# A change to a kernel

A Trainium2 kernel in raw Bass. Each change is traced through the code before it is run; then its result is given, and at the end why.

## The inputs

From the reference program:

~~~python
kernel_name = 'mk_vit_tower_cls_d1_tok_img768_r4_6aee12'
~~~

The reference program's inputs, by name, type and shape:

~~~text
x: float32 [64, 3, 224, 224]
cls_tok: float32 [1, 1, 192]
L0_tok_ln1_g: float32 [768]
L0_tok_ln1_b: float32 [768]
L0_tok_W_proj: float32 [768, 192]
L0_tok_b_proj: float32 [192]
L0_tok_ln2_g: float32 [192]
L0_tok_ln2_b: float32 [192]
L0_tok_pos_embedding: float32 [1, 197, 192]
L0_tok_cls_token: float32 [1, 1, 192]
L0_attn_qkv_w: float32 [2304, 192]
L0_attn_proj_w: float32 [192, 768]
L0_attn_proj_b: float32 [192]
L0_attn_tab_kv: float32 [30, 64]
L0_attn_tab_kh: float32 [30, 64]
L0_attn_tab_vv: float32 [30, 64]
L0_attn_tab_vh: float32 [30, 64]
L0_ffn_w_fc_sh: float32 [192, 192]
L0_ffn_w_proj_sh: float32 [192, 192]
L0_ffn_w1: float32 [8, 192, 192]
L0_ffn_w2: float32 [8, 192, 192]
L0_ffn_router_w: float32 [8, 192]
L0_ffn_balance_bias: float32 [8]
~~~

## The kernel

This version passes the check below. Parts that the changes do not touch are left out, as marked.

~~~python
import numpy as np
import concourse.bass as bass
from concourse import mybir
from contextlib import ExitStack
fp32 = mybir.dt.float32
ALU = mybir.AluOpType
ACT = mybir.ActivationFunctionType
AX = mybir.AxisListType
B, CH, IMG, PATCH = 64, 3, 224, 16
SIDE = IMG // PATCH
NTOK = SIDE * SIDE + 2
DIM = 192
# ... lines 13 to 15 left out
EXPERTS = 8
EPS = 1e-5
# ... lines 18 to 20 left out
GT = GB * NTOK
HALF = NTOK // 2
TILES = 2 * GB
PRIMED = 1
C0, C1 = 128, DIM - 128
class Steps:
    def __init__(self, eng, sem, base=0):
        self.eng, self.sem, self.base, self.n = eng, sem, base, 0
    def did(self, ins):
        ins.then_inc(self.sem, 1)
        self.n += 1
    def settle(self):
        self.eng.wait_ge(self.sem, self.base + self.n)
    def settle_apart(self, passed):
        self.settle()
        self.eng.sem_inc(passed, 1)
class Memory:
    def __init__(self, nc, ctx, stage):
        self.nc, self.ctx, self.stage = nc, ctx, stage
    def sb(self, name, shape, dt=fp32):
        return self.ctx.enter_context(self.nc.sbuf_tensor(f"{self.stage}_{name}", shape, dt))
    def bank(self, name):
        return self.ctx.enter_context(self.nc.psum_tensor(f"{self.stage}_{name}", [128, 512], fp32))
    def sem(self, name):
        return self.ctx.enter_context(self.nc.semaphore(f"{self.stage}_{name}"))
def view(ap, dims, offset=0):
    return bass.AP(tensor=ap.tensor, offset=ap.offset + offset, ap=[list(ap.ap[0])] + [list(d) for d in dims])
def make_identity(pool, nc, ident, sem):
    nc.gpsimd.memset(ident[:, :], 0.0).then_inc(sem, 1)
    pool.wait_ge(sem, 1)
    nc.gpsimd.affine_select(out=ident[:, :], in_=ident[:, :], compare_op=ALU.not_equal, fill=1.0, base=0,
                            pattern=[[-1, 128]], channel_multiplier=1).then_inc(sem, 1)
def tokens_stage(nc, x, cls_tok, ln1_g, ln1_b, w_proj, b_proj, ln2_g, ln2_b, pos, cls_token, hidden0):
    P = GB * SIDE
    KC = PDIM // 128
    XROW = PATCH * IMG
    with ExitStack() as ctx:
# ... lines 58 to 67 left out
        eps = m.sb("eps", [128, 1])
# ... lines 69 to 72 left out
        rows = m.sb("rows", [P, 2, SIDE, DIM])
# ... lines 74 to 76 left out
        t_bank = [[m.bank(f"t{v}{i}") for i in range(2)] for v in range(2)]
        y_bank = [m.bank(f"y{v}") for v in range(2)]
        pixels_in = [m.sem(f"pixels_in{s}") for s in range(2)]
        consts_in, ident_made = m.sem("consts_in"), m.sem("ident_made")
        bias_full, w_scaled = m.sem("bias_full"), m.sem("w_scaled")
        dve_step, pool_step, passed = m.sem("dve_step"), m.sem("pool_step"), m.sem("passed")
        mv1_made, sd1_made, shift1_made = m.sem("mv1_made"), m.sem("sd1_made"), m.sem("shift1_made")
        mv2_made, sd2_made, y_made = m.sem("mv2_made"), m.sem("sd2_made"), m.sem("y_made")
        normed_made, turned, patchT_made, projected = (m.sem("normed_made"), m.sem("turned"), m.sem("patchT_made"),
                                                       m.sem("projected"))
        rows_normed, rows_made = m.sem("rows_normed"), m.sem("rows_made")
        rows_out = [m.sem(f"rows_out{s}") for s in range(2)]
        b1x_made, cls_made, cls_out, posb_made = m.sem("b1x_made"), m.sem("cls_made"), m.sem("cls_out"), m.sem("posb_made")
# ... lines 90 to 92 left out
        with nc.Block() as block:
            @block.sync
            def _(sp):
                for s in (*rows_out, turned, patchT_made, y_made, rows_normed):
                    sp.sem_inc(s, PRIMED)
                def load(g, s):
                    for j in range(GB):
                        sp.dma_start(pixels[SIDE * j:SIDE * (j + 1), s, :, :],
                                     x_rows[bass.ds(g * GB + j, 1)].rearrange("a r c n -> (a r) c n")
                                     ).then_inc(pixels_in[s], 16)
                def store(g, s):
                    sp.wait_ge(rows_made, g + 1)
                    for j in range(GB):
                        sp.dma_start(hid_rows[bass.ds(g * GB + j, 1)].rearrange("a r w d -> (a r) w d"),
                                     rows[SIDE * j:SIDE * (j + 1), s, :, :]).then_inc(rows_out[s], 16)
                load(0, 0)
                load(1, 1)
                with sp.Fori(0, (GROUPS - 2) // 2) as pair:
                    gg = pair * 2
                    for s in range(2):
                        sp.wait_ge(normed_made, (gg + s + 1) * SIDE)
                        load(gg + s + 2, s)
                        store(gg + s, s)
                sp.sem_inc(pixels_in[0], 16 * GB)
                for s in range(2):
                    store(GROUPS - 2 + s, s)
                for s in range(2):
                    sp.wait_ge(rows_out[s], 16 * GB * (GROUPS // 2) + PRIMED)
            @block.scalar
            def _(act):
                act.wait_ge(b1x_made, 1)
                def deviation1(n):
                    act.wait_ge(mv1_made, n)
                    nc.scalar.activation(rstd1[:, :, :], mv1[:, :, 1:2], ACT.Sqrt, bias=eps[0:P, :]).then_inc(sd1_made, 1)
                def normalise(s, wv, t):
                    v = wv % 2
                    if wv >= 2:
                        act.wait_ge(turned, t - 1 + PRIMED)
# ... lines 131 to 134 left out
                with act.Fori(0, GROUPS // 2) as pair:
                    gg = pair * 2
                    for s in range(2):
# ... lines 138 to 140 left out
                        for wv in range(SIDE):
# ... lines 142 to 144 left out
                            act.wait_ge(turned, t + 1 + PRIMED)
# ... lines 146 to 152 left out
                        nc.scalar.activation(rstd2[:, :, :], mv2[:, :, 1:2], ACT.Sqrt, bias=eps[0:P, :]).then_inc(sd2_made, 1)
            @block.gpsimd
            def _(pool):
# ... lines 156 to 175 left out
                with pool.Fori(0, GROUPS // 2) as pair:
                    gg = pair * 2
                    for s in range(2):
                        g = gg + s
                        pool.wait_ge(rows_normed, g + 1 + PRIMED)
# ... lines 181 to 183 left out
                        nc.gpsimd.tensor_tensor(rows[:, s, :, :], rows[:, s, :, :], posb[:, :, :], ALU.add).then_inc(rows_made, 1)
                pool.wait_ge(cls_out, 16)
            @block.vector
            def _(dve):
# ... lines 188 to 222 left out
                with dve.Fori(0, GROUPS // 2) as pair:
                    gg = pair * 2
                    for s in range(2):
# ... lines 226 to 228 left out
                        dve.wait_ge(rows_normed, g + PRIMED)
                        for wv in range(SIDE + 1):
# ... lines 231 to 239 left out
                            if wv:
                                dve.wait_ge(y_made, t + 1 + PRIMED)
# ... lines 242 to 249 left out
                        dve.wait_ge(rows_out[s], gg * (8 * GB) + PRIMED)
# ... lines 251 to 257 left out
            def _(pe):
# ... lines 259 to 264 left out
                def turn(wv, t, g):
                    v = wv % 2
                    pe.wait_ge(normed_made, t + 1)
                    if wv >= 2:
                        pe.wait_ge(patchT_made, t - 1 + PRIMED)
                    else:
                        pe.wait_ge(patchT_made, g * SIDE + PRIMED)
                    for k in range(KC):
                        ins = nc.tensor.transpose(t_bank[v][k // 3][:, (k % 3) * P:(k % 3 + 1) * P],
                                                  normed[:, v, 128 * k:128 * (k + 1)], ident[0:P, 0:P])
                    ins.then_inc(turned, 1)
                def project(wv, t, g):
                    v = wv % 2
                    pe.wait_ge(patchT_made, t + 1 + PRIMED)
                    if wv >= 2:
                        pe.wait_ge(y_made, t - 1 + PRIMED)
                    else:
                        pe.wait_ge(y_made, g * SIDE + PRIMED)
# ... lines 283 to 292 left out
def attention_stage(nc, hidden0, qkv_w, proj_w, proj_b, tab_kv, tab_kh, tab_vv, tab_vh, hidden1):
# ... lines 294 to 297 left out
    HC = 396
# ... lines 299 to 301 left out
    with ExitStack() as ctx:
# ... lines 303 to 306 left out
        xT0, xT1 = m.sb("xT0", [C0, GT]), m.sb("xT1", [C1, GT])
# ... lines 308 to 326 left out
        eps = m.sb("eps", [128, 1])
        p_bank = [m.bank(f"p{i}") for i in range(2)]
        s_bank = [m.bank(f"s{i}") for i in range(2)]
        t_bank = [m.bank(f"t{i}") for i in range(2)]
        o_bank = [m.bank(f"o{i}") for i in range(2)]
        mv_made, sd_made = m.sem("mv_made"), m.sem("sd_made")
        consts_in, onehot_made, zeroed = m.sem("consts_in"), m.sem("onehot_made"), m.sem("zeroed")
        tables_in, tables_made, raw_in = m.sem("tables_in"), m.sem("tables_made"), [m.sem(f"raw_in{i}") for i in range(2)]
        hid_in, resid_made = m.sem("hid_in"), m.sem("resid_made")
        norm_made, dve_step, passed = m.sem("norm_made"), m.sem("dve_step"), m.sem("passed")
        full = [m.sem(f"full{i}") for i in range(2)]
        free = [m.sem(f"free{i}") for i in range(2)]
        prep_full, prep_free = m.sem("prep_full"), m.sem("prep_free")
        scores, peaks, exps, probs, turned, probT_made, outs, outs_used = (
            m.sem("scores"), m.sem("peaks"), m.sem("exps"), m.sem("probs"), m.sem("turned"), m.sem("probT_made"),
            m.sem("outs"), m.sem("outs_used"))
        hidden_out = m.sem("hidden_out")
# ... lines 344 to 353 left out
        def group_rhs(src, a):
            off, n, step = q_cols(a)
# ... lines 356 to 360 left out
        ROWSPAN = [(0, 57), (57, 56), (113, 56), (169, 29)]
# ... lines 362 to 381 left out
        with nc.Block() as block:
            @block.sync
            def _(sp):
                for s in (hidden_out, *free):
                    sp.sem_inc(s, PRIMED)
                sp.dma_start(hid[:, :, :], h0_tiles[:, 0:TILES, :]).then_inc(hid_in, 16)
                with sp.Fori(0, GROUPS) as g:
                    sp.wait_ge(norm_made, (g + 1) * TURN)
                    sp.wait_ge(resid_made, g + 1)
                    sp.dma_start(hid[:, :, :], h0_tiles[:, bass.ds(((g + 1) % GROUPS) * TILES, TILES), :]).then_inc(hid_in, 16)
                    for bank in range(2):
                        sp.wait_ge(free[bank], (g + 1) * G_JOBS + PRIMED)
                    sp.dma_start(h1_tiles[:, bass.ds(g * TILES, TILES), :], resid[:, :, :]).then_inc(hidden_out, 16)
                sp.wait_ge(hid_in, 16 * (GROUPS + 1))
                sp.wait_ge(hidden_out, 16 * GROUPS + PRIMED)
            @block.gpsimd
            def _(pool):
# ... lines 399 to 402 left out
                W = 1 + 15 * SIDE
                nc.gpsimd.memset(onehot[:, :], 0.0)
                nc.gpsimd.memset(rowhot[:, :], 1.0).then_inc(onehot_made, 1)
                cols = onehot[:, 1:W].rearrange("p (r c) -> p r c", c=SIDE)
                for n, (dst, pattern, base, mult, op, fill) in enumerate((
# ... lines 408 to 413 left out
                    nc.gpsimd.affine_select(out=dst, in_=dst, compare_op=op, fill=fill, base=base, pattern=pattern,
                                            channel_multiplier=mult).then_inc(onehot_made, 1)
# ... lines 416 to 441 left out
                with pool.Fori(0, GROUPS) as g:
                    pool.wait_ge(hid_in, g * 16 + 16)
                    pool.wait_ge(hidden_out, g * 16 + PRIMED)
# ... lines 445 to 447 left out
            def _(act):
                for n, (kind, t) in enumerate(prep_jobs()):
# ... lines 450 to 454 left out
                    else:
                        act.dma_start(dst[:, 0:128], proj_w[0:128, 128 * t:128 * t + 128]).then_inc(raw_in[n % 2], 16)
                        act.dma_start(dst[0:C1, 128:256], proj_w[128:DIM, 128 * t:128 * t + 128]).then_inc(raw_in[n % 2], 16)
                act.wait_ge(tables_made, 1)
                act.wait_ge(mv_made, 1)
                nc.scalar.activation(sd[:, :, :], mv[:, :, 1:2], ACT.Sqrt, bias=eps[0:HALF, :]).then_inc(sd_made, 1)
                with act.Fori(0, GROUPS) as g:
                    base = g * G_JOBS
                    def job(kind, p, j):
# ... lines 464 to 468 left out
                        if kind == "turn":
                            cols = slice(j * NTOK, (j + 1) * NTOK)
                            nc.scalar.activation(xT0[:, cols], bank[:, 0:NTOK], ACT.Copy)
                            ins = nc.scalar.activation(xT1[:, cols], bank[0:C1, NTOK:2 * NTOK], ACT.Copy)
                        elif j < 4:
                            cols = slice(j * HC, (j + 1) * HC)
# ... lines 475 to 477 left out
                        elif j < 8:
                            cols = slice((j - 4) * HC, (j - 3) * HC)
                            nc.scalar.activation(kx[0:64, s, 0, cols], bank[0:64, 0:HC], ACT.Copy)
                            ins = nc.scalar.activation(kx[64:128, s, 1, cols], bank[64:128, 0:HC], ACT.Copy)
                        elif j < 12:
                            first, n = ROWSPAN[j - 8]
# ... lines 484 to 493 left out
                    for i in range(STEPS + 2):
                        n = g * STEPS + i
                        if i < STEPS:
                            act.wait_ge(peaks, n + 1)
                            if i >= 2:
                                act.wait_ge(turned, n - 1)
# ... lines 500 to 506 left out
                        if i >= 2:
                            act.wait_ge(turned, n - 2 + 1)
# ... lines 509 to 513 left out
                    nc.scalar.activation(sd[:, :, :], mv[:, :, 1:2], ACT.Sqrt, bias=eps[0:HALF, :]).then_inc(sd_made, 1)
            @block.vector
            def _(dve):
# ... lines 517 to 538 left out
                for n, (kind, t) in enumerate(prep_jobs()):
                    dve.wait_ge(prep_full, n + 1)
                    bank = p_bank[n % 2]
                    if kind == "qkv":
                        nc.vector.tensor_copy(wT0[:, t // 6, t % 6, :], bank[:, 0:128])
                        nc.vector.tensor_copy(wT1[:, t // 6, t % 6, :], bank[0:C1, 128:256]).then_inc(prep_free, 1)
# ... lines 545 to 554 left out
                dve.wait_ge(hid_in, 16)
# ... lines 556 to 562 left out
                with dve.Fori(0, GROUPS) as g:
# ... lines 564 to 568 left out
                    for j in range(TURN):
# ... lines 570 to 574 left out
                        ins.then_inc(norm_made, 1)
                    def job(kind, p, j):
                        k, s = order[kind, p, j], p % 2
                        bank, up_to = p_bank[k % 2], base + k // 2 + 1
                        if kind == "first" and 12 <= j < 16:
                            span = COLBANKS[j - 12]
                            n = len(span)
                            if j == 12:
                                for b in range(2):
                                    dve.wait_ge(free[b], through(base, kind, p, 11, b) + PRIMED)
# ... lines 585 to 589 left out
                        elif kind == "last" and j < 4:
                            first, n = ROWSPAN[j]
# ... lines 592 to 596 left out
                        elif kind == "last" and j < 8:
                            span = COLBANKS[j - 4]
                            n = len(span)
                            if j == 4:
                                for b in range(2):
                                    dve.wait_ge(free[b], through(base, kind, p, 3, b) + PRIMED)
# ... lines 603 to 606 left out
                        elif kind == "last":
                            if p == 0:
                                dve.wait_ge(resid_made, g + 1)
                            elif j == 8:
                                for b in range(2):
                                    dve.wait_ge(free[b], through(base, kind, p - 1, 15, b) + PRIMED)
# ... lines 613 to 621 left out
                    for i in range(STEPS + 4):
# ... lines 623 to 627 left out
                        if i >= 4:
# ... lines 629 to 631 left out
                            cols = slice(b * NTOK, (b + 1) * NTOK)
                            lo, ext = (64, 32) if head else (0, 64)
# ... lines 634 to 648 left out
                        if 4 * UNIT <= i < 5 * UNIT:
                            t = i - 4 * UNIT
                            if t == 0:
                                dve.wait_ge(hid_in, (g + 2) * 16)
# ... lines 653 to 664 left out
            def _(pe):
                pe.wait_ge(onehot_made, 9)
                for n, (kind, t) in enumerate(prep_jobs()):
                    pe.wait_ge(raw_in[n % 2], 16 * sum(1 if k == "qkv" else 2 for k, _ in prep_jobs()[n % 2:n + 1:2]))
# ... lines 669 to 684 left out
                with pe.Fori(0, GROUPS) as g:
                    base = g * G_JOBS
                    def all_read(kind, p, j):
                        for b in range(2):
                            pe.wait_ge(free[b], through(base, kind, p, j, b) + PRIMED)
                    def job(kind, p, j):
                        k, s = order[kind, p, j], p % 2
                        bank = p_bank[k % 2]
                        if kind == "turn":
                            pe.wait_ge(norm_made, g * TURN + j + 1)
# ... lines 695 to 702 left out
                        pe.wait_ge(free[k % 2], base + k // 2 + PRIMED)
                        if kind == "turn":
                            for t in range(2):
                                src = norm[:, (2 * j + t) % 4, :]
                                nc.tensor.transpose(bank[:, t * HALF:(t + 1) * HALF], src[:, 0:C0], ident[0:HALF, 0:HALF])
                                ins = nc.tensor.transpose(bank[0:C1, NTOK + t * HALF:NTOK + (t + 1) * HALF], src[:, C0:DIM],
                                                          ident[0:HALF, 0:HALF])
                        elif kind == "first" and j < 8:
                            cols = slice(j % 4 * HC, (j % 4 + 1) * HC)
                            nc.tensor.matmul(bank[:, 0:HC], wT0[:, j // 4, p, :], xT0[:, cols], start=True, stop=False)
                            ins = nc.tensor.matmul(bank[:, 0:HC], wT1[:, j // 4, p, :], xT1[:, cols], start=False, stop=True)
                        elif kind == "first" and j < 12:
# ... lines 715 to 718 left out
                        elif kind == "first" and j < 16:
                            span = COLBANKS[j - 12]
                            n = len(span)
                            for i, c in enumerate(span):
                                ins = nc.tensor.matmul(view(bank[0:64, :], [[n * SIDE, GB], [1, SIDE]], i * SIDE), tq[:, 16 + 13 - c, :],
                                                       group_rhs(q2[:, :], 16 + 13 - c), start=True, stop=True)
                        elif kind == "first":
                            for t in range(4):
                                cols = slice((4 * (j - 16) + t) * HALF, (4 * (j - 16) + t + 1) * HALF)
                                out = bank[0:HALF, t * 128:(t + 1) * 128]
                                nc.tensor.matmul(out, xT0[:, cols], wT0[:, 2, p, :], start=True, stop=False)
                                ins = nc.tensor.matmul(out, xT1[:, cols], wT1[:, 2, p, :], start=False, stop=True)
# ... lines 731 to 735 left out
                        elif j < 8:
                            span = COLBANKS[j - 4]
                            n = len(span)
                            for i, c in enumerate(span):
                                ins = nc.tensor.matmul(view(bank[:, :], [[n * SIDE, GB], [1, SIDE]], i * SIDE), tv[:, 16 + 13 - c, :],
                                                       group_rhs(rx[:, s, :], 16 + 13 - c), start=True, stop=True)
                        else:
                            for t in range(2):
                                cols = slice((2 * (j - 8) + t) * HALF, (2 * (j - 8) + t + 1) * HALF)
                                ins = nc.tensor.matmul(bank[0:HALF, t * DIM:(t + 1) * DIM], oT[:, s, cols], pw[:, p, :],
# ... lines 746 to 749 left out
                    for i in range(STEPS + 3):
                        n = g * STEPS + i
                        if i < STEPS:
                            p, b, head = i // UNIT, i % UNIT // 2, i % 2
                            if i % UNIT == 0:
                                all_read("first", p, FIRST - 1)
# ... lines 756 to 764 left out
                        if 2 <= i < STEPS + 2:
# ... lines 766 to 769 left out
                            for k in range(2):
                                for h in range(2):
                                    ins = nc.tensor.transpose(
                                        t_bank[j % 2][0:HALF, k * NTOK + h * HALF:k * NTOK + (h + 1) * HALF],
                                        prob[:, j % 2, h, k * HALF:(k + 1) * HALF], ident[0:HALF, 0:HALF])
                            ins.then_inc(turned, 1)
# ... lines 776 to 782 left out
                            pe.wait_ge(probT_made, n - 3 + 1)
                            if i >= 5:
                                pe.wait_ge(outs_used, n - 4)
                            for k in range(2):
                                ins = nc.tensor.matmul(o_bank[j % 2][0:M, 0:NTOK], vx[:, p % 2, 2 * b + k, v0:v0 + M],
                                                       probT[:, j % 2, k * NTOK:(k + 1) * NTOK],
                                                       start=(k == 0), stop=(k == 1))
                            ins.then_inc(outs, 1)
                    for j in closing:
                        job(*j)
def experts_stage(nc, hidden1, w_fc_sh, w_proj_sh, w1, w2, router_w, balance_bias, out):
    TB = 3
    BT = TB * 128
    BLOCKS = B * NTOK // BT
# ... lines 797 to 827 stand in the diff
        h_tiles = hidden1.rearrange("b n d -> (b n) d").rearrange("(t p) d -> p t d", p=128)
        o_tiles = out.rearrange("b n d -> (b n) d").rearrange("(t p) d -> p t d", p=128)
        DOWNS = [(EXPERTS, [(12, 0, 128), (13, 0, 64)])]
# ... lines 831 to 840 stand in the diff
                def store(it, s):
                    sp.wait_ge(summed, (it + 1) * TB * MLPS + PRIMED)
# ... lines 843 to 880 stand in the diff
                        pool.wait_ge(relu_made[n % 2], it * (HT // 2) + n // 2 + 1 + PRIMED)
                        nc.gpsimd.tensor_tensor(hidden[0:rows, j, :], relu[0:rows, n % 4, :], relu[0:rows, n % 4, :], ALU.mult
# ... lines 883 to 913 stand in the diff
                    st.did(ins)
                    st.settle_apart(passed)
                    for t in range(TB):
                        ins = nc.vector.bn_aggr(mv[:, t, :], stat[:, t, :])
                    ins.then_inc(mv_made, 1)
# ... lines 919 to 930 stand in the diff
                    def wide(ap):
                        return view(ap, [[1, TB], [0, EXPERTS]])
                    def const(ap):
                        return view(ap, [[0, TB], [1, EXPERTS]])
                    dve.wait_ge(expo_made, it + 1)
                    step(nc.vector.tensor_scalar(expo[:, :, :], expo[:, :, :], 1.0, None, ALU.add))
                    step(nc.vector.reciprocal(sc[:, :, :], expo[:, :, :]))
                    step(nc.vector.tensor_tensor(sb_[:, :, :], sc[:, :, :], const(bb[:, :]), ALU.add))
                    cur = sb_
                    for pick in (first, second):
                        step(nc.vector.tensor_reduce(top[:, :, 0], cur[:, :, :], AX.X, ALU.max))
                        step(nc.vector.tensor_tensor(eq[:, :, :], cur[:, :, :], wide(top[:, :, 0]), ALU.is_equal))
                        step(nc.vector.tensor_tensor(eq[:, :, :], eq[:, :, :], const(ranks[:, :]), ALU.mult))
                        step(nc.vector.tensor_reduce(top[:, :, 0], eq[:, :, :], AX.X, ALU.max))
                        step(nc.vector.tensor_tensor(pick[:, :, :], eq[:, :, :], wide(top[:, :, 0]), ALU.is_equal))
                        if pick is first:
                            step(nc.vector.scalar_tensor_tensor(left[:, :, :], first[:, :, :], -1e30, sb_[:, :, :], ALU.mult, ALU.add))
                            cur = left
                    step(nc.vector.tensor_tensor(eq[:, :, :], first[:, :, :], second[:, :, :], ALU.add))
                    step(nc.vector.tensor_tensor(weight[:, :, :], eq[:, :, :], sc[:, :, :], ALU.mult))
# ... lines 951 to 1060 stand in the diff
    hidden1 = nc.dram_tensor("hidden1", [B, NTOK, DIM], fp32, kind="Internal").ap()
    tokens_stage(nc, x, cls_tok, ln1_g, ln1_b, w_proj, b_proj, ln2_g, ln2_b, pos, cls_token, hidden0)
    attention_stage(nc, hidden0, qkv_w, proj_w, proj_b, tab_kv, tab_kh, tab_vv, tab_vh, hidden1)
    experts_stage(nc, hidden1, w_fc_sh, w_proj_sh, w1, w2, router_w, balance_bias, out)
_INS = ['x', 'cls_tok', 'L0_tok_ln1_g', 'L0_tok_ln1_b', 'L0_tok_W_proj', 'L0_tok_b_proj', 'L0_tok_ln2_g',
        'L0_tok_ln2_b', 'L0_tok_pos_embedding', 'L0_tok_cls_token', 'L0_attn_qkv_w', 'L0_attn_proj_w',
        'L0_attn_proj_b', 'L0_attn_tab_kv', 'L0_attn_tab_kh', 'L0_attn_tab_vv', 'L0_attn_tab_vh',
        'L0_ffn_w_fc_sh', 'L0_ffn_w_proj_sh', 'L0_ffn_w1', 'L0_ffn_w2', 'L0_ffn_router_w', 'L0_ffn_balance_bias']
def kernel(**inputs):
    import concourse.bacc as bacc
    from concourse.bass_utils import run_bass_kernel_spmd
    nc = bacc.Bacc("TRN2", target_bir_lowering=False, num_devices=1)
    arrays, args = {}, []
    for name in _INS:
        a = np.ascontiguousarray(inputs[name])
# ... lines 1076 to 1081 left out
~~~

## The check

Each version is built for the chip and then run in the instruction-level simulator with its race detector on. The run must end, and the outputs must be finite and agree with the reference within bounds. A version can fail by a data race, a semaphore race, a deadlock, NaN or inf, wrong values, a read of memory that it has not written, or a refusal by the build. The simulator fills memory that was never written with NaN and refuses most reads of bytes that still belong to an earlier tile. The race detector takes semaphore waits and drains, with what follows from them, as order. Queue order serves between TensorE's matmuls and transposes, except in the row-tile case below; on another engine it does not order a compute instruction's write after an earlier compute instruction's read, whatever the distance. It also counts as data races, when nothing orders them, two engines on one PSUM bank and 32-partition quadrant, reads included; two matmuls from different row tiles of one tiling mode into one bank and quadrant; and two Pool instructions in which different Q7 cores both read or both write the same 16 partitions, the cores being counted from each operand's start partition. A wait on an engine's compute instruction covers its earlier compute instructions. Most reads of SBUF or PSUM bytes last written under another tensor's name are refused, padding included.

## Change 1, to the kernel above

~~~diff
--- before.py
+++ after.py
@@ -797,31 +797,36 @@
     MLPS = EXPERTS + 1
     HID = MLPS * DIM
     HT = (HID + 127) // 128
+    fp32r = mybir.dt.float32r
     with ExitStack() as ctx:
         m = Memory(nc, ctx, "ffn")
         hid = m.sb("hid", [128, 2, TB, DIM])
         norm = m.sb("norm", [128, TB, DIM])
         acc = m.sb("acc", [128, 2, TB, DIM])
-        xT0, xT1 = m.sb("xT0", [C0, 2, BT]), m.sb("xT1", [C1, 2, BT])
-        up0, up1 = m.sb("up0", [C0, HID]), m.sb("up1", [C1, HID])
+        x0h, x0l = m.sb("x0h", [C0, BT], fp32r), m.sb("x0l", [C0, BT], fp32r)
+        x1 = m.sb("x1", [128, BT], fp32r)
+        raw0, raw1 = m.sb("raw0", [C0, HID + EXPERTS]), m.sb("raw1", [C1, HID + EXPERTS])
+        w0h, w0l = m.sb("w0h", [C0, HID + EXPERTS], fp32r), m.sb("w0l", [C0, HID + EXPERTS], fp32r)
+        w1h, w1l = m.sb("w1h", [128, HID + EXPERTS], fp32r), m.sb("w1l", [128, HID + EXPERTS], fp32r)
         down = m.sb("down", [128, HT, DIM])
         hidden = m.sb("hidden", [128, HT, BT])
         relu = m.sb("relu", [128, 4, BT])
-        rw0, rw1 = m.sb("rw0", [C0, EXPERTS]), m.sb("rw1", [C1, EXPERTS])
         bb, ranks = m.sb("bb", [128, EXPERTS]), m.sb("ranks", [128, EXPERTS])
         ident = m.sb("ident", [128, 128])
         stat, mv, sd = m.sb("stat", [128, TB, 6]), m.sb("mv", [128, TB, 2]), m.sb("sd", [128, TB, 1])
         eps = m.sb("eps", [128, 1])
         mv_made, sd_made = m.sem("mv_made"), m.sem("sd_made")
-        expo, sc, sb_, eq, first, left, second, weight, gate = (m.sb(n, [128, TB, EXPERTS]) for n in (
-            "expo", "score", "biased", "eq", "first", "left", "second", "weight", "gate"))
+        expo, sc, sb_, eq, first, left, second, weight = (m.sb(n, [128, TB, EXPERTS]) for n in (
+            "expo", "score", "biased", "eq", "first", "left", "second", "weight"))
+        gate = m.sb("gate", [128, 2, TB, EXPERTS])
         top = m.sb("top", [128, TB, 1])
         t_bank = [m.bank(f"t{i}") for i in range(2)]
         h_bank = [m.bank(f"h{i}") for i in range(2)]
         y_bank = [m.bank(f"y{i}") for i in range(3)]
         r_bank = m.bank("r")
-        w_in, ranks_made, hid_in = m.sem("w_in"), m.sem("ranks_made"), [m.sem(f"hid_in{i}") for i in range(2)]
-        norm_made, turned, xT_made, dve_step = m.sem("norm_made"), m.sem("turned"), m.sem("xT_made"), m.sem("dve_step")
+        w_in, router_in, w_made, ranks_made, hid_in = m.sem("w_in"), m.sem("router_in"), m.sem("w_made"), m.sem("ranks_made"), [m.sem(f"hid_in{i}") for i in range(2)]
+        norm_made, turned, high_made, xT_made, dve_step = (m.sem("norm_made"), m.sem("turned"), m.sem("high_made"),
+                                                           m.sem("xT_made"), m.sem("dve_step"))
         routed, expo_made, passed = m.sem("routed"), m.sem("expo_made"), m.sem("passed")
         up_done, relu_made, squared = m.sem("up_done"), [m.sem(f"relu_made{i}") for i in range(2)], m.sem("squared")
         down_done, summed, acc_out = m.sem("down_done"), m.sem("summed"), [m.sem(f"acc_out{i}") for i in range(2)]
@@ -831,10 +836,13 @@
         for i in range(EXPERTS // 2):
             DOWNS += [(2 * i, [(3 * i, 0, 128), (3 * i + 1, 0, 64)]), (2 * i + 1, [(3 * i + 2, 0, 128), (3 * i + 1, 64, 64)])]
         UPS = [12, 13] + list(range(12))
+        AFTER = [[0, 1], [], [2, 3, 4], [], [5, 6, 7], [], [8, 9, 10], [], [11, 12, 13]]
+        RELU_BEFORE = [max(n for n in range(HT) if n % 4 == b) - HT for b in range(4)]
+        WEIGHTS = 8
         with nc.Block() as block:
             @block.sync
             def _(sp):
-                for s in (down_done, turned, *acc_out, xT_made, *relu_made, summed):
+                for s in (*acc_out, *relu_made, summed):
                     sp.sem_inc(s, PRIMED)
                 def load(it, s):
                     sp.dma_start(hid[:, s, :, :], h_tiles[:, bass.ds(it * TB, TB), :]).then_inc(hid_in[s], 16)
@@ -843,38 +851,37 @@
                     sp.dma_start(o_tiles[:, bass.ds(it * TB, TB), :], acc[:, s, :, :]).then_inc(acc_out[s], 16)
                 load(0, 0)
                 load(1, 1)
-                with sp.Fori(0, (BLOCKS - 3) // 2) as pair:
-                    ii = pair * 2
+                sp.dma_start(raw0[:, 0:EXPERTS * DIM].rearrange("c (e h) -> c e h", e=EXPERTS),
+                             w1[:, 0:C0, :].rearrange("e c h -> c e h")).then_inc(w_in, 16)
+                sp.dma_start(raw1[:, 0:EXPERTS * DIM].rearrange("c (e h) -> c e h", e=EXPERTS),
+                             w1[:, C0:DIM, :].rearrange("e c h -> c e h")).then_inc(w_in, 16)
+                sp.dma_start(raw0[:, EXPERTS * DIM:HID], w_fc_sh[0:C0, :]).then_inc(w_in, 16)
+                sp.dma_start(raw1[:, EXPERTS * DIM:HID], w_fc_sh[C0:DIM, :]).then_inc(w_in, 16)
+                sp.dma_start(down[:, 0:12, :], w2.rearrange("e h d -> (e h) d").rearrange("(t p) d -> p t d", p=128)).then_inc(w_in, 16)
+                sp.dma_start(down[:, 12, :], w_proj_sh[0:128, :]).then_inc(w_in, 16)
+                sp.dma_start(down[0:64, 13, :], w_proj_sh[128:DIM, :]).then_inc(w_in, 16)
+                sp.dma_start(bb[:, :], bass.AP(tensor=balance_bias.tensor, offset=balance_bias.offset,
+                                               ap=[[0, 128], [1, EXPERTS]])).then_inc(w_in, 16)
+                with sp.Fori(0, BLOCKS // 2) as pair:
                     for s in range(2):
-                        store(ii + s, s)
-                        load(ii + s + 2, s)
-                store(BLOCKS - 3, 0)
-                load(BLOCKS - 1, 0)
-                store(BLOCKS - 2, 1)
+                        it = pair * 2 + s
+                        sp.wait_ge(summed, it * TB * MLPS + TB + PRIMED)
+                        load((it + 2) % BLOCKS, s)
+                        store(it, s)
                 store(BLOCKS - 1, 0)
+                sp.wait_ge(hid_in[0], 16 * (BLOCKS // 2 + 1))
+                sp.wait_ge(hid_in[1], 16 * (BLOCKS // 2 + 1))
                 sp.wait_ge(acc_out[0], 16 * (BLOCKS // 2 + 1) + PRIMED)
                 sp.wait_ge(acc_out[1], 16 * (BLOCKS // 2) + PRIMED)
             @block.gpsimd
             def _(pool):
+                with nc.allow_non_contiguous_dma(reason="a small weight, transposed"):
+                    pool.dma_start(raw0[:, HID:], router_w[:, 0:C0].rearrange("e c -> c e")).then_inc(router_in, 16)
+                    pool.dma_start(raw1[:, HID:], router_w[:, C0:DIM].rearrange("e c -> c e")).then_inc(router_in, 16)
                 make_identity(pool, nc, ident, ranks_made)
                 nc.gpsimd.iota(ranks[:, :], [[-1, EXPERTS]], base=EXPERTS, channel_multiplier=0,
                                allow_small_or_imprecise_dtypes=True).then_inc(ranks_made, 1)
-                for e in range(EXPERTS):
-                    pool.dma_start(up0[:, e * DIM:(e + 1) * DIM], w1[e, 0:C0, :]).then_inc(w_in, 16)
-                    pool.dma_start(up1[:, e * DIM:(e + 1) * DIM], w1[e, C0:DIM, :]).then_inc(w_in, 16)
-                pool.dma_start(up0[:, EXPERTS * DIM:], w_fc_sh[0:C0, :]).then_inc(w_in, 16)
-                pool.dma_start(up1[:, EXPERTS * DIM:], w_fc_sh[C0:DIM, :]).then_inc(w_in, 16)
-                pool.dma_start(down[:, 0:12, :], w2.rearrange("e h d -> (e h) d").rearrange("(t p) d -> p t d", p=128)).then_inc(w_in, 16)
-                pool.dma_start(down[:, 12, :], w_proj_sh[0:128, :]).then_inc(w_in, 16)
-                pool.dma_start(down[0:64, 13, :], w_proj_sh[128:DIM, :]).then_inc(w_in, 16)
-                with nc.allow_non_contiguous_dma(reason="a small weight, transposed"):
-                    pool.dma_start(rw0[:, :], router_w[:, 0:C0].rearrange("e c -> c e")).then_inc(w_in, 16)
-                    pool.dma_start(rw1[:, :], router_w[:, C0:DIM].rearrange("e c -> c e")).then_inc(w_in, 16)
-                pool.dma_start(bb[:, :], bass.AP(tensor=balance_bias.tensor, offset=balance_bias.offset,
-                                                 ap=[[0, 128], [1, EXPERTS]])).then_inc(w_in, 16)
-                pool.wait_ge(w_in, 16 * (2 * MLPS + 6))
                 with pool.Fori(0, BLOCKS) as it:
-                    pool.wait_ge(down_done, it * TB * MLPS + PRIMED)
                     for n in range(HT):
                         j = UPS[n]
                         rows = 64 if j == 13 else 128
@@ -883,31 +890,40 @@
                                                 ).then_inc(squared, 1)
             @block.scalar
             def _(act):
-                def turn_copy(k, s):
+                def deviation(k):
                     act.wait_ge(mv_made, k + 1)
                     nc.scalar.activation(sd[:, :, :], mv[:, :, 1:2], ACT.Sqrt, bias=eps[:, :]).then_inc(sd_made, 1)
-                    act.wait_ge(turned, k + 1 + PRIMED)
-                    nc.scalar.activation(xT0[:, s, :], t_bank[0][:, 0:BT], ACT.Copy)
-                    nc.scalar.activation(xT1[:, s, :], t_bank[1][0:C1, 0:BT], ACT.Copy).then_inc(xT_made, 1)
-                def body(it, s, last=False):
-                    act.wait_ge(routed, it + 1)
+                def high(k):
+                    act.wait_ge(turned, k + 1)
+                    nc.scalar.activation(x0h[:, :], t_bank[0][:, 0:BT], ACT.Copy)
+                    nc.scalar.activation(x1[0:C1, :], t_bank[1][0:C1, 0:BT], ACT.Copy).then_inc(high_made, 1)
+                def exponentials(k):
+                    act.wait_ge(routed, k + 1)
                     nc.scalar.activation(expo[:, :, :], r_bank[:, 0:TB * EXPERTS].rearrange("p (t e) -> p t e", t=TB),
                                          ACT.Exp, scale=-1.0).then_inc(expo_made, 1)
-                    for n in range(HT // 2):
-                        act.wait_ge(up_done, it * HT + 2 * n + 1)
-                        if n >= 2:
-                            act.wait_ge(squared, it * HT + 2 * n - 3)
-                        nc.scalar.activation(relu[:, 2 * n % 4, :], h_bank[0][:, 0:BT], ACT.Relu).then_inc(relu_made[0], 1)
-                    if not last:
-                        turn_copy(it + 1, 1 - s)
-                turn_copy(0, 0)
-                with act.Fori(0, (BLOCKS - 1) // 2) as pair:
-                    ii = pair * 2
-                    body(ii, 0)
-                    body(ii + 1, 1)
-                body(BLOCKS - 1, 0, last=True)
+                def relus(k, numbers):
+                    for n in numbers:
+                        if n % 2 == 0:
+                            act.wait_ge(up_done, k * HT + n + 1)
+                            before = n - 4 if n >= 4 else RELU_BEFORE[n]
+                            if n >= 4 or not isinstance(k, int):
+                                act.wait_ge(squared, k * HT + before + 1)
+                            nc.scalar.activation(relu[:, n % 4, :], h_bank[0][:, 0:BT], ACT.Relu).then_inc(relu_made[0], 1)
+                act.wait_ge(w_made, 1)
+                deviation(0)
+                high(0)
+                exponentials(0)
+                relus(0, range(HT))
+                deviation(1)
+                with act.Fori(0, BLOCKS - 1) as it:
+                    high(it + 1)
+                    exponentials(it + 1)
+                    for numbers in AFTER:
+                        relus(it + 1, numbers)
+                    deviation(it + 2)
             @block.vector
             def _(dve):
+                nc.vector.memset(eps[:, :], EPS).then_inc(w_made, 1)
                 def layernorm(k, s, st):
                     for t in range(TB):
                         ins = nc.vector.bn_stats(stat[:, t, :], hid[:, s, t, :])
@@ -919,12 +935,16 @@
                     dve.wait_ge(sd_made, k + 1)
                     st.did(nc.vector.reciprocal(sd[:, :, :], sd[:, :, :]))
                     st.settle()
-                    dve.wait_ge(turned, k + PRIMED)
                     for t in range(TB):
                         ins = nc.vector.tensor_scalar(norm[:, t, :], hid[:, s, t, :], mv[:, t, 0:1], sd[:, t, :],
                                                       ALU.subtract, ALU.mult)
                     ins.then_inc(norm_made, 1)
-                def route(it, st):
+                def low(k):
+                    dve.wait_ge(high_made, k + 1)
+                    nc.vector.tensor_tensor(x0l[:, :], t_bank[0][:, 0:BT], x0h[:, :].bitcast(fp32), ALU.subtract)
+                    nc.vector.tensor_tensor(x1[C1:128, :], t_bank[1][0:C1, 0:BT], x1[0:C1, :].bitcast(fp32), ALU.subtract
+                                            ).then_inc(xT_made, 1)
+                def route(it, s, st):
                     def step(ins):
                         st.did(ins)
                         st.settle()
@@ -951,110 +971,123 @@
                     step(nc.vector.reduce_sum(top[:, :, 0], weight[:, :, :], AX.X))
                     step(nc.vector.tensor_scalar(top[:, :, :], top[:, :, :], 1e-20, None, ALU.add))
                     step(nc.vector.reciprocal(top[:, :, :], top[:, :, :]))
-                    step(nc.vector.tensor_tensor(gate[:, :, :], weight[:, :, :], wide(top[:, :, 0]), ALU.mult))
-                R = 20
-                KI = 2 + R
-                def relus(it):
-                    for n in range(HT // 2):
-                        rows = 64 if UPS[2 * n + 1] == 13 else 128
-                        dve.wait_ge(up_done, it * HT + 2 * n + 2)
-                        if n >= 2:
-                            dve.wait_ge(squared, it * HT + 2 * n - 2)
-                        nc.vector.tensor_scalar(relu[0:rows, (2 * n + 1) % 4, :], h_bank[1][0:rows, 0:BT], 0.0, None, ALU.max
-                                                ).then_inc(relu_made[1], 1)
+                    step(nc.vector.tensor_tensor(gate[:, s, :, :], weight[:, :, :], wide(top[:, :, 0]), ALU.mult))
+                def relus(k, numbers):
+                    for n in numbers:
+                        if n % 2:
+                            rows = 64 if UPS[n] == 13 else 128
+                            dve.wait_ge(up_done, k * HT + n + 1)
+                            before = n - 4 if n >= 4 else RELU_BEFORE[n]
+                            if n >= 4 or not isinstance(k, int):
+                                dve.wait_ge(squared, k * HT + before + 1)
+                            nc.vector.tensor_scalar(relu[0:rows, n % 4, :], h_bank[1][0:rows, 0:BT], 0.0, None, ALU.max
+                                                    ).then_inc(relu_made[1], 1)
                 def sums(it, s, k):
                     e = DOWNS[k][0]
                     for t in range(TB):
                         n = it * TB * MLPS + k * TB + t
-                        dve.wait_ge(down_done, n + 1 + PRIMED)
+                        dve.wait_ge(down_done, n + 1)
                         y = y_bank[t][:, 0:DIM]
                         if k == 0:
                             nc.vector.tensor_tensor(acc[:, s, t, :], y, hid[:, s, t, :], ALU.add).then_inc(summed, 1)
                         else:
                             if t == 0:
                                 dve.wait_ge(summed, it * TB * MLPS + k * TB + PRIMED)
-                            nc.vector.scalar_tensor_tensor(acc[:, s, t, :], y, gate[:, t, e:e + 1], acc[:, s, t, :],
+                            nc.vector.scalar_tensor_tensor(acc[:, s, t, :], y, gate[:, s, t, e:e + 1], acc[:, s, t, :],
                                                            ALU.mult, ALU.add).then_inc(summed, 1)
-                def body(it, s, stores, next_loaded):
-                    st = Steps(dve, dve_step, 2 + it * KI)
-                    route(it, st)
-                    relus(it)
-                    dve.wait_ge(acc_out[s], stores + PRIMED)
-                    for k in range(3):
-                        sums(it, s, k)
-                    if next_loaded is not None:
-                        dve.wait_ge(hid_in[1 - s], next_loaded)
-                        layernorm(it + 1, 1 - s, st)
-                        assert st.n == KI, st.n
-                    for k in range(3, MLPS):
-                        sums(it, s, k)
-                dve.wait_ge(w_in, 16 * (2 * MLPS + 6))
+                dve.wait_ge(hid_in[0], 16)
+                first_steps = Steps(dve, dve_step, 0)
+                layernorm(0, 0, first_steps)
+                dve.wait_ge(w_in, 16 * WEIGHTS)
+                dve.wait_ge(router_in, 32)
+                nc.vector.tensor_copy(w0h[:, :], raw0[:, :])
+                for lo in (0, C1):
+                    ins = nc.vector.tensor_copy(w1h[lo:lo + C1, :], raw1[:, :])
+                ins.then_inc(w_made, 1)
+                dve.wait_ge(w_made, 2)
+                nc.vector.tensor_tensor(w0l[:, :], raw0[:, :], w0h[:, :].bitcast(fp32), ALU.subtract)
+                for lo in (0, C1):
+                    ins = nc.vector.tensor_tensor(w1l[lo:lo + C1, :], raw1[:, :], w1h[0:C1, :].bitcast(fp32), ALU.subtract)
+                ins.then_inc(w_made, 1)
+                low(0)
                 dve.wait_ge(ranks_made, 3)
-                nc.vector.memset(eps[:, :], EPS)
-                dve.wait_ge(hid_in[0], 16)
-                layernorm(0, 0, Steps(dve, dve_step, 0))
-                with dve.Fori(0, (BLOCKS - 1) // 2) as pair:
-                    ii = pair * 2
+                route(0, 0, first_steps)
+                relus(0, range(HT))
+                dve.wait_ge(hid_in[1], 16)
+                layernorm(1, 1, first_steps)
+                K_BODY = first_steps.n - 2
+                with dve.Fori(0, BLOCKS // 2) as pair:
                     for s in range(2):
-                        body(ii + s, s, ii * 8, ii * 8 + 16 * (s + 1))
-                body(BLOCKS - 1, 0, 16 * (BLOCKS // 2), None)
+                        it = pair * 2 + s
+                        st = Steps(dve, dve_step, first_steps.n + it * K_BODY)
+                        low(it + 1)
+                        dve.wait_ge(acc_out[s], pair * 16 + PRIMED)
+                        for k in range(MLPS):
+                            sums(it, s, k)
+                            relus(it + 1, AFTER[k])
+                            if k == 3:
+                                route(it + 1, 1 - s, st)
+                            if k == 6:
+                                dve.wait_ge(hid_in[s], pair * 16 + 32)
+                                layernorm(it + 2, s, st)
+                        assert st.n == K_BODY, (st.n, K_BODY)
+                dve.wait_ge(acc_out[0], 16 * (BLOCKS // 2) + PRIMED)
+                for k in range(MLPS):
+                    sums(BLOCKS - 1, 0, k)
             @block.tensor
             def _(pe):
                 def turn(k):
                     pe.wait_ge(norm_made, k + 1)
-                    pe.wait_ge(xT_made, k + PRIMED)
                     for t in range(TB):
                         cols = slice(t * 128, (t + 1) * 128)
                         nc.tensor.transpose(t_bank[0][:, cols], norm[:, t, 0:C0], ident[:, :])
                         ins = nc.tensor.transpose(t_bank[1][0:C1, cols], norm[:, t, C0:DIM], ident[:, :])
                     ins.then_inc(turned, 1)
-                def up(it, s, n):
-                    j = UPS[n]
-                    rows = 64 if j == 13 else 128
-                    if n % 2 == 0:
-                        pe.wait_ge(relu_made[0], it * (HT // 2) + n // 2 + PRIMED)
-                    else:
-                        pe.wait_ge(relu_made[1], it * (HT // 2) + n // 2 + PRIMED)
-                    o = h_bank[n % 2][0:rows, 0:BT]
-                    nc.tensor.matmul(o, up0[:, 128 * j:128 * j + rows], xT0[:, s, :], start=True, stop=False)
-                    nc.tensor.matmul(o, up1[:, 128 * j:128 * j + rows], xT1[:, s, :], start=False, stop=True).then_inc(up_done, 1)
+                def route(k):
+                    pe.wait_ge(xT_made, k + 1)
+                    for t in range(TB):
+                        cols, wc = slice(t * 128, (t + 1) * 128), slice(HID, HID + EXPERTS)
+                        o = r_bank[:, t * EXPERTS:(t + 1) * EXPERTS]
+                        parts = ((x0h, w0h), (x0l, w0h), (x0h, w0l), (x0l, w0l), (x1, w1h), (x1, w1l))
+                        for i, (a, b) in enumerate(parts):
+                            ins = nc.tensor.matmul(o, a[:, cols], b[:, wc], start=(i == 0), stop=(i == len(parts) - 1))
+                    ins.then_inc(routed, 1)
+                def ups(k, numbers):
+                    for n in numbers:
+                        j = UPS[n]
+                        rows = 64 if j == 13 else 128
+                        wc = slice(128 * j, 128 * j + rows)
+                        pe.wait_ge(relu_made[n % 2], k * (HT // 2) + n // 2 + PRIMED)
+                        o = h_bank[n % 2][0:rows, 0:BT]
+                        parts = ((w0h, x0h), (w0h, x0l), (w0l, x0h), (w1h, x1), (w1l, x1))
+                        for i, (a, b) in enumerate(parts):
+                            ins = nc.tensor.matmul(o, a[:, wc], b[:, :], start=(i == 0), stop=(i == len(parts) - 1))
+                        ins.then_inc(up_done, 1)
                 def down_(it, k):
+                    parts = DOWNS[k][1]
+                    pe.wait_ge(squared, it * HT + max(UPS.index(j) for j, _, _ in parts) + 1)
                     for t in range(TB):
                         n = it * TB * MLPS + k * TB + t
-                        if k:
-                            pe.wait_ge(summed, n - TB + 1 + PRIMED)
-                        else:
-                            pe.wait_ge(summed, it * TB * MLPS + PRIMED)
-                        parts = DOWNS[k][1]
+                        pe.wait_ge(summed, (n - TB + 1 if k else it * TB * MLPS) + PRIMED)
                         for i, (j, r0, rows) in enumerate(parts):
                             ins = nc.tensor.matmul(y_bank[t][:, 0:DIM], hidden[r0:r0 + rows, j, t * 128:(t + 1) * 128],
                                                    down[r0:r0 + rows, j, :], start=(i == 0), stop=(i == len(parts) - 1))
                         ins.then_inc(down_done, 1)
-                def body(it, s, last=False):
-                    pe.wait_ge(xT_made, it + 1 + PRIMED)
-                    for t in range(TB):
-                        cols = slice(t * 128, (t + 1) * 128)
-                        o = r_bank[:, t * EXPERTS:(t + 1) * EXPERTS]
-                        nc.tensor.matmul(o, xT0[:, s, cols], rw0[:, :], start=True, stop=False)
-                        ins = nc.tensor.matmul(o, xT1[:, s, cols], rw1[:, :], start=False, stop=True)
-                    ins.then_inc(routed, 1)
-                    for n in range(HT):
-                        up(it, s, n)
-                    pe.wait_ge(squared, (it + 1) * HT)
-                    for k in range(3):
-                        down_(it, k)
-                    if not last:
-                        turn(it + 1)
-                    for k in range(3, MLPS):
-                        down_(it, k)
-                pe.wait_ge(w_in, 16 * (2 * MLPS + 6))
                 pe.wait_ge(ranks_made, 2)
                 turn(0)
-                with pe.Fori(0, (BLOCKS - 1) // 2) as pair:
-                    ii = pair * 2
-                    body(ii, 0)
-                    body(ii + 1, 1)
-                body(BLOCKS - 1, 0, last=True)
+                pe.wait_ge(w_made, 3)
+                route(0)
+                ups(0, range(HT))
+                with pe.Fori(0, BLOCKS - 1) as it:
+                    turn(it + 1)
+                    down_(it, 0)
+                    route(it + 1)
+                    ups(it + 1, AFTER[0])
+                    for k in range(1, MLPS):
+                        down_(it, k)
+                        ups(it + 1, AFTER[k])
+                for k in range(MLPS):
+                    down_(BLOCKS - 1, k)
 def vit_tower(nc, x, cls_tok, ln1_g, ln1_b, w_proj, b_proj, ln2_g, ln2_b, pos, cls_token, qkv_w, proj_w, proj_b,
               tab_kv, tab_kh, tab_vv, tab_vh, w_fc_sh, w_proj_sh, w1, w2, router_w, balance_bias, out):
     hidden0 = nc.dram_tensor("hidden0", [B, NTOK, DIM], fp32, kind="Internal").ap()
~~~

### Trace

1. The hunks in order.
- Setup: xT0/xT1, up0/up1, rw0/rw1 go. fp32r x0h, x0l, x1, w0h, w0l, w1h, w1l come, with fp32 raw0/raw1. gate gains two slots. New semaphores are router_in, w_made, high_made.
- Schedule tables: AFTER, RELU_BEFORE, WEIGHTS.
- Sync: fewer primed semaphores, weight loads moved here, one loop of 16 pairs, loads gated on `summed`.
- Pool: router loads on router_in; the weight wait and the down_done wait are gone.
- Scalar: deviation, high, exponentials, relus, with a loop over BLOCKS - 1.
- Vector: eps memset first, layernorm without the `turned` wait, new low, weight splitting, and sums interleaved with relus, route and layernorm.
- Tensor: route, ups and down_ interleaved.

2. Sizes. HID = 9*192 = 1728, HT = 14, BT = 384, BLOCKS = 64*198/384 = 33, and TB*MLPS = 27. The new raw and w tensors take 6 * 1736 * 4 = 41,664 bytes per partition, beside down 10,752, hidden 21,504 and relu 6,144, with the rest small. That is far below the roughly 208 KiB the Trainium skill gives as usable. PSUM holds 2+2+3+1 = 8 banks, as before.

3. Do the split operands have written bytes under their own names? DVE writes w0h whole and w1h in both halves, then `dve.wait_ge(w_made, 2)`, then w0l and w1l. PE waits `w_made, 3`. x0h and x1[0:64] come from ACT, and x0l and x1[64:128] from DVE after `high_made`. raw0 and raw1 are covered by w_in at 16*8 (eight sync loads counted) and router_in at 32. The product x1 with w1h plus w1l gives (high+low) times both weight parts. Closed.

4. Sync counts. hid_in[0] gets 16 initially and 16 more loads: 272 = 16*(16+1). The same holds for hid_in[1]. At it=30 block 32 goes to slot 0; at it=31 block 0 goes to slot 1 as a spare. `summed, it*27 + 3 + 1` covers the k=0 reads of hid, and DVE's earlier layernorm reads with them. The overwrite is ordered.

5. Is hidden overwritten while down_ still reads it, with the Pool's down_done wait removed? Pool's square for n waits relu_made, which waits up_done. `ups(it + 1, AFTER[k])` follows `down_(it, k)` on PE, so up_done covers those reads. n=0,1 are j=12,13, read by DOWNS[0]. n=2,3,4 are j=0,1,2, read by DOWNS[1] and DOWNS[2], and follow down_ 2. n=11..13 are j=9..11, read by DOWNS[7] and DOWNS[8], and follow down_ 8. This closes.

6. norm without `turned`: layernorm(2) follows low(1) on DVE. low(1) waits high_made 2, and ACT's high(1) waited turned 2. The PE reads of norm are therefore finished. t_bank: turn(1) waits norm_made 2, which DVE gives after low(0). x0h: high(1) waits turned 2, which covers PE's ups(0). All ordered.

7. Prologue progress. DVE's memset gives w_made 1. ACT runs deviation(0), giving sd_made 1. DVE finishes layernorm(0), PE turn(0), ACT high(0), DVE the weights and low(0). PE runs route(0) and ups(0), ACT exponentials(0), and both relu engines serve n=0..13. The Pool squares them. DVE's layernorm(1) gives mv_made 2; ACT's deviation(1) follows its last relu(0) and gives sd_made 2. Nothing in layernorm(1) is needed by ups(0), so this completes.

8. First loop trip, it=0, up to k=6. PE runs turn(1), down_(0,0), route(1), ups(1,[0,1]), then down_ and ups in turn. ACT runs high(1), exponentials(1) and its even relus. DVE runs low(1), then sums and relus, and route(1) at k=3; its expo_made 2 is available because PE's route(1) came before down_(0,1). At k=6 DVE has done sums 6 and `relus(it + 1, AFTER[6])`, which is n=9 of [8, 9, 10].

9. Can DVE's layernorm at k=6 finish? It loads its slot with `hid_in[0] >= 32`, met because sync's gate was sums k=0. It issues bn_aggr, giving mv_made 3, then meets `dve.wait_ge(sd_made, k + 1)` with k=2, so sd_made must reach 3.

10. Who gives the third sd_made? Only deviation increments it: deviation(0), deviation(1), then `deviation(it + 2)` at the end of ACT's body. That call stands after `for numbers in AFTER: relus(it + 1, numbers)`, so after relus(1,[11,12,13]). Of these n=12 is even, and ACT waits `up_done >= 1*14 + 12 + 1 = 27`.

11. Who gives up_done 27? PE in `ups(1, AFTER[8])`, which follows `down_(0, 8)` in PE's stream. down_(0,8) at t=0 has n=24 and waits `summed >= 24 - 3 + 1 + 1 = 23`. summed starts at 1 and sums 0..6 add 21, giving 22. The value 23 comes from sums(0,0,7) at t=0.

12. Where is sums k=7? On DVE, in the loop after k=6, hence behind layernorm(2), which is stopped on sd_made 3. The ring is DVE on sd_made 3, ACT on up_done 27, PE on summed 23, DVE. down_(0,7) only needs sums 6 and runs, but AFTER[7] is empty and ups n=12 still lies behind down_(0,8). No other increment of summed, up_done or sd_made exists in this stage apart from sync's priming of summed, already counted. The Trainium skill describes each engine as following its own instruction stream and waiting on semaphores; a wait blocks what follows it. PE's pull-ahead concerns weight loads only and lets no matmul pass.

13. Forecast. The ring in steps 9 to 12 depends on program order and counts alone, so it is met on the first loop trip on every schedule. No ordering gap was found in the buffers traced before it; the fp32r operand forms remain a small risk of a build refusal. The likely outcome is that the kernel stops with DVE, ACT and PE each waiting on the next.

Verdict before the run: it deadlocks (chance of passing: 3 in 100).

### Result

The version deadlocked.

~~~text
DeadlockException: Deadlock detected!
simulate(): machine quiescent with 15 timeline(s) still parked — deadlock:
  Core 0: DVE waits for ACT, ACT waits for PE, PE waits for DVE.
  The program has branches, so an instruction said to be still to come may never run.
  Core 0: DVE is stuck at I-8352 (Reciprocal, kernel.py:936): ffn_sd_made (Sem157) is 2 and must be >= 3. ACT I-8002 (Activation, kernel.py:895) would add 1, but comes 4 instructions after I-7997, where ACT is stuck.
  Core 0: ACT is stuck at I-7997 (EventSemaphore, just before kernel.py:911): ffn_up_done (Sem172) is 25 and must be >= 27. PE I-8905 (Matmult, kernel.py:1064) adds 1 on each pass of its loop, and PE is stuck in that loop at I-9108; 13 more instructions would add to it.
  Core 0: PE is stuck at I-9108 (Matmult, kernel.py:1073): ffn_summed (Sem177) is 22 and must be >= 23. DVE I-8135 (TensorTensor, kernel.py:992) adds 1 on each pass of its loop, and DVE is stuck in that loop at I-8352; 80 more instructions would add to it.
  Core 0: SP is stuck at I-9308 (FusedRegOps, just before kernel.py:851): ffn_summed (Sem177) is 22 and must be >= 28. 
~~~

## Trying a fix

Steps 9 to 12 of the trace found this ring: `ffn_sd_made` 2 of 3 stops DVE, `ffn_up_done` 25 of 27 stops ACT, `ffn_summed` 22 of 23 stops PE. SP's 28 only follows. The repair places `deviation(it + 2)` after `AFTER[6]`, matching DVE's `layernorm`.

~~~diff
--- before.py
+++ after.py
@@ -919,7 +919,8 @@
                     high(it + 1)
                     exponentials(it + 1)
-                    for numbers in AFTER:
+                    for k, numbers in enumerate(AFTER):
                         relus(it + 1, numbers)
-                    deviation(it + 2)
+                        if k == 6:
+                            deviation(it + 2)
             @block.vector
             def _(dve):
~~~

ACT then needs only `up_done` 25 before the deviation, and `mv_made` 3 needs nothing behind ACT's wait, so DVE can reach sums 7. Each body still gives one `sd_made`, 34 in all, and `mv_made` and `sd_made` still guard `mv` and `sd`. The remaining risk is a second fault that the early stop hid: a late race in the new pipeline, or wrong values from the fp32r products. Chance of passing: 87 in 100.

The patched version passed the check.

The pass confirms that moving the call breaks the ring, and no fault was hidden behind it in the simulator; the patched version was not run on a chip. The patch cures the fault and keeps the change, though ACT's relu n=12 now stands behind `mv_made`. "ACT then needs only `up_done` 25" is too narrow: relu n=10 also waits `squared` 21. DVE's `if k == 6:` moved to 7 would also serve by the counts, untried.

## Why change 1 failed

A wait blocks what follows it in its engine's stream; the ring follows from that rule and from the counts in the code. Before the change, PE issued every `up` of a block before `pe.wait_ge(squared, (it + 1) * HT)` and the first `down_`, so no relu that ACT ran before `turn_copy` hung on a sum of the same body. A chip would hang too (not run); the Trainium skill's hang page names an unsatisfiable set of semaphore waits as a cause.

The trace in hindsight. The forecast was right, and steps 9 to 12 decided it: the message shows the ring they name. SP's stop is its first store, a consequence. The result settles the doubt of step 13 about "the fp32r operand forms": the build accepted them, and the patched version, changed only in ACT's loop, passed with them. That pass also bears out the orderings of steps 5 and 6 under the checker.

To carry over. When loop bodies of several engines are interleaved by hand, follow what the producer's engine must finish before each producer call back to the waiting engine, and place the call so that none of it depends on work that stands behind the wait. The same point of the schedule in both loops is one placement to try, not a requirement.
